# A change to a kernel

A Trainium2 kernel in raw Bass. Each change is traced through the code before it is run; then its result is given, and at the end why.

## The kernel

This version passes the check below. Parts that the changes do not touch are left out, as marked.

~~~python
from contextlib import ExitStack
import concourse.bass as bass
from concourse import mybir
ALU = mybir.AluOpType
ACT = mybir.ActivationFunctionType
AX_X = mybir.AxisListType.X
F32 = mybir.dt.float32
F32R = mybir.dt.float32r
ENG = mybir.EngineType
P = 128
BLOCK = 512
LN_EPS = 1e-5
LR = 0.01
WD = 0.01
MAX_ALR = 0.1
ADAM_EPS = 1e-8
def widths(D, E, HF):
    packs = []
    for names in ((("Wk", D), ("Wv", D), ("W1", D), ("Wlr", D), ("blr", 1), ("vectors", 7 + E * HF // D)),
                  (("W2", D), ("W2T", D), ("Wq", D), ("rW", E), ("rb", E), ("b2", D))):
        pack, first = {}, 0
        for name, width in names:
            pack[name] = (first, width)
            first += width
        packs.append((pack, first))
    return packs
def memory_and_experts(nc, x, early, late, fW1, fW2, out):
    B, S, D = x.shape
    E, H, HF = fW1.shape
    N = B * S
    T = N // P
    NB = N // BLOCK
    TB = BLOCK // P
    C = HF // P
    assert D == P and H == P and T == NB * TB
    UNITS = NB * E * C
    UB = E * C
    PIECES = 4
    GRAD_SCALE = 2.0 * MAX_ALR / D
    x_v = x.rearrange("b s d -> (b s) d").rearrange("(p t) d -> p t d", p=P)
    out_v = out.rearrange("b s d -> (b s) d").rearrange("(p t) d -> p t d", p=P)
    with ExitStack() as ctx:
        def sb(name, shape, dt=F32):
            return ctx.enter_context(nc.sbuf_tensor(name, shape, dt))
        def sem(name):
            return ctx.enter_context(nc.semaphore(name))
        bank = [ctx.enter_context(nc.psum_tensor(f"bank{i}", [P, BLOCK], F32)) for i in range(8)]
# ... lines 48 to 52 left out
        vT = sb("vT", [P, N])
        sig1 = sb("sig1", [P, N])
        s1 = sb("s1", [P, N])
        h1T = sb("h1T", [P, N])
        sig2 = sb("sig2", [P, N])
        s2 = sb("s2", [P, N])
        alrT = sb("alrT", [P, N])
        qT = sb("qT", [P, N])
        k_tok = sb("k_tok", [P, T, D])
        h1_tok = sb("h1_tok", [P, T, D])
        dz2_tok = kT[:].rearrange("p (t d) -> p t d", d=D)
        dz1_tok = h1T[:].rearrange("p (t d) -> p t d", d=D)
        hvT, dh1T = vT, vT
        dpT = alrT
        u2T, dz2T = sig2, sig2
        d2T = sig2
        u1T, dz1T = sig1, sig1
        d1T = s1
        r_sig1, r_h1T, r_sig2, rT = s1, xnT, s2, vT
        zT = alrT
        zt_tok = h1_tok
        w_pad = qT[:].rearrange("p (t d) -> p t d", d=P)
        z_hi = sb("z_hi", [P, N], F32R)
        z_lo = sb("z_lo", [P, N], F32R)
        wT = sb("wT", [P, N], F32R)
        fW_raw = sb("fW_raw", [P, E * HF])
        fW1_hi = sb("fW1_hi", [P, E * HF], F32R)
        fW1_lo = sb("fW1_lo", [P, E * HF], F32R)
        fW2_hi = sb("fW2_hi", [P, E * C * H], F32R)
        fW2_lo = sb("fW2_lo", [P, E * C * H], F32R)
        sel = sb("sel", [P, E], F32R)
        RING, SPLIT_RING = 6, 5
        dead = [tensor[:, i * BLOCK:(i + 1) * BLOCK] for tensor in (sig1, s1, sig2) for i in range(4)]
        g_buf, t_buf = dead[:RING], dead[RING:]
        oT = s2
        y_tok = xnT[:].rearrange("p (t d) -> p t d", d=D)
        hi_buf = [sb(f"hi_buf{i}", [P, BLOCK], F32R) for i in range(SPLIT_RING)]
        lo_buf = [sb(f"lo_buf{i}", [P, BLOCK], F32R) for i in range(SPLIT_RING)]
        ident = sb("ident", [P, P])
        (early_at, early_width), (late_at, late_width) = widths(D, E, HF)
        early_sb = sb("early_sb", [P, early_width])
        late_sb = sb("late_sb", [P, late_width])
        def part(pack, at, name):
            first, width = at[name]
            return pack[:, first:first + width]
        wk_sb, wv_sb, w1_sb, wlr_b, blr_b, cols = (part(early_sb, early_at, n) for n in early_at)
        w2_sb, w2T_sb, wq_sb, rw_sb, rb_b, b2_stack = (part(late_sb, late_at, n) for n in late_at)
        BK, BQ, BV, B1, B2, G, BB, FB1 = range(8)
        w1n, w2n = sb("w1n", [P, P]), sb("w2n", [P, P])
        adam_tmp = sb("adam_tmp", [P, 2, P])
        gb = sb("gb", [P, 2, NB])
        gbs = sb("gbs", [P, 2])
        gb_tmp = sb("gb_tmp", [P, 2])
        bn = sb("bn", [P, 2])
        b2_hi = sb("b2_hi", [P, H], F32R)
        b2_lo = sb("b2_lo", [P, H], F32R)
        stats = sb("stats", [P, T, 6])
        LX, LR_, L1, LZ, LY = range(5)
        mv = sb("mv", [P, 5, T, 2])
        vpe = sb("vpe", [P, 5, T])
        rstd = sb("rstd", [P, 5, T])
        shift = sb("shift", [P, 2, T])
        minus_half = sb("minus_half", [P, TB])
        ramp = sb("ramp", [P, TB, E])
        lg, ex, pr, eq, oh1, oh2 = (kT[:, i * T * E:(i + 1) * T * E].rearrange("p (t e) -> p t e", e=E)
# ... lines 118 to 129 left out
        rstd_ready = [sem(f"rstd_ready{i}") for i in range(5)]
        xn_ready, k_mm, kT_ready, v_mm, vT_ready, z1_mm, sig1_ready = (sem(n) for n in (
            "xn_ready", "k_mm", "kT_ready", "v_mm", "vT_ready", "z1_mm", "sig1_ready"))
        s1_done, h1_done, hv_done, alr_mm, alr_ready, z2_mm, sig2_ready, s2_done = (sem(n) for n in (
            "s1_done", "h1_done", "hv_done", "alr_mm", "alr_ready", "z2_mm", "sig2_ready", "s2_done"))
        e_done, u2_done, d2_done, dz2_done, dh1_mm, dh1_done, u1_done, d1_done, dz1_done = (
            sem(n) for n in ("e_done", "u2_done", "d2_done", "dz2_done", "dh1_mm", "dh1_done",
                             "u1_done", "d1_done", "dz1_done"))
        tr_mm, tr_out, q_mm, qT_ready, gw2_mm, gw1_mm, w2n_ready, w1n_ready, bn_ready = (
            sem(n) for n in ("tr_mm", "tr_out", "q_mm", "qT_ready", "gw2_mm", "gw1_mm",
                             "w2n_ready", "w1n_ready", "bn_ready"))
        rz1_mm, rsig1_ready, rh1_done, rz2_mm, rsig2_ready, r_done, r_tr = (sem(n) for n in (
            "rz1_mm", "rsig1_ready", "rh1_done", "rz2_mm", "rsig2_ready", "r_done", "r_tr"))
        x1_ready, zt_ready, zt_tr, zT_ready, zhi_done, zlo_done = (
            sem(n) for n in ("x1_ready", "zt_ready", "zt_tr",
                             "zT_ready", "zhi_done", "zlo_done"))
        lg_mm, lg_shift, ex_ready, w_ready, w_tr, wT_ready = (sem(n) for n in (
            "lg_mm", "lg_shift", "ex_ready", "w_ready", "w_tr", "wT_ready"))
        rs1_done, rs2_done, shift_ready, lg_read, dp_done = (sem(n) for n in (
            "rs1_done", "rs2_done", "shift_ready", "lg_read", "dp_done"))
        h_mm, g_done, wb_mm, t_done, hi_done, lo_done, y_mm = (sem(n) for n in (
            "h_mm", "g_done", "wb_mm", "t_done", "hi_done", "lo_done", "y_mm"))
        oT_ready, o_tr, y_ready, yn_done = (sem(n) for n in (
            "oT_ready", "o_tr", "y_ready", "yn_done"))
        TURNS = [("x", 0), ("x", 1), ("x", 2)]
        for w in range(NB + 1):
            TURNS += [turn for turn in (("dz2", w - 1), ("k", w), ("h1", w), ("dz1", w - 1), ("x", w + 3))
                      if 0 <= turn[1] < NB]
        def turn(kind, b):
            return TURNS.index((kind, b))
        WARM_UP = 24
        KEEP = (2, 4, 4, 12, 4, 6, 6, 8)
        Y_TR, Y_STATS, Y_NORM = 1, 2, 5
        ROUTER, ROUTER_STEPS, EXP, EXP_PIECES, W_TR = 0, 3, 1, 6, 11
        ROUTER_0, ROUTER_STEPS_0, EXP_0 = 3, 5, 4
        R_TR, NORM_R, RESIDUAL, NORM_Z, Z_TR, Z_LOW = 3, 5, 8, 11, 13, 14
        RZ1, RZ2 = (0, 1, 2, 0), (3, 5, 6, 2)
        H_AHEAD, WB_AHEAD, T_AHEAD, HI_AHEAD, LO_AHEAD = 5, 4, 3, 3, 2
        def tiles(b):
            return range(TB * b, TB * b + TB)
        def cut(tensor, b):
            return tensor[:, b * BLOCK:(b + 1) * BLOCK]
        def tok(tensor, b):
            return tensor[:, TB * b:TB * b + TB, :]
        def col(i):
            return cols[:, i:i + 1]
        def bank3(i):
            return bank[i][:].rearrange("p (t d) -> p t d", d=P)
        block = ctx.enter_context(nc.Block())
        @block.sync
        def _(sp):
            def load_x(b):
                sp.dma_start(tok(x_tok, b), tok(x_v, b)).then_inc(x_in[b], 16)
            load_x(0)
            sp.dma_start(early_sb[:], early).then_inc(early_in, 16)
            load_x(1)
            load_x(2)
            sp.dma_start(late_sb[:], late).then_inc(late_in, 16)
            load_x(3)
            sp.dma_start(fW_raw[:].rearrange("p (e f) -> p e f", f=HF),
                         fW1.rearrange("e h f -> h e f")).then_inc(fw1_in, 16)
            sp.wait_ge(fw_lo_done, PIECES)
            sp.dma_start(fW_raw[:].rearrange("p (e h) -> p e h", h=H),
                         fW2.rearrange("e (c f) h -> f (e c) h", f=P)).then_inc(fw2_in, 16)
            for b in range(NB):
                sp.wait_ge(yn_done, b + 1)
                sp.dma_start(tok(out_v, b), tok(x1_tok, b)).then_inc(out_done, 16)
            sp.wait_ge(out_done, 16 * NB)
        @block.gpsimd
        def _(pool):
            pool.memset(ident[:], 0.0).then_inc(zeroed, 1)
            pool.wait_ge(zeroed, 1)
            pool.affine_select(out=ident[:], in_=ident[:], compare_op=ALU.not_equal, fill=1.0, base=0,
                               pattern=[[-1, P]], channel_multiplier=1).then_inc(ident_ready, 1)
            pool.memset(minus_half[:], -0.5).then_inc(half_ready, 1)
            pool.wait_ge(half_ready, 1)
            def rsqrt(ln, b):
                pool.wait_ge(vpe_ready[ln], b + 1)
                pool.tensor_tensor(rstd[:, ln, TB * b:TB * b + TB], vpe[:, ln, TB * b:TB * b + TB],
                                   minus_half[:], ALU.pow).then_inc(rstd_ready[ln], 1)
            rsqrt(LX, 0)
            rsqrt(LX, 1)
            rsqrt(LX, 2)
            rsqrt(LX, 3)
            pool.iota(ramp[:], pattern=[[0, TB], [-1, E]], base=E, channel_multiplier=0,
                      allow_small_or_imprecise_dtypes=True).then_inc(ramp_ready, 1)
            def split_weights(layer, piece, loaded, hi, lo):
                if piece == 0:
                    pool.wait_ge(loaded, 16)
                s = slice(piece * E * HF // PIECES, (piece + 1) * E * HF // PIECES)
                pool.tensor_scalar(hi[:, s], fW_raw[:, s], 1.0, 0.0, ALU.mult, ALU.add).then_inc(fw_hi_done, 1)
                pool.wait_ge(fw_hi_done, layer * PIECES + piece + 1)
                pool.tensor_tensor(lo[:, s], fW_raw[:, s], hi[:, s].bitcast(F32),
                                   ALU.subtract).then_inc(fw_lo_done, 1)
            pieces = [(0, piece, fw1_in, fW1_hi, fW1_lo) for piece in range(PIECES)]
            pieces += [(1, piece, fw2_in, fW2_hi, fW2_lo) for piece in range(PIECES)]
            split_weights(*pieces[0])
            for w in range(NB):
                pool.wait_ge(h1_done, w + 1)
                pool.wait_ge(vT_ready, w + 1)
                pool.tensor_tensor(cut(hvT, w), cut(h1T, w), cut(vT, w), ALU.subtract).then_inc(hv_done, 1)
                split_weights(*pieces[w + 1])
                pool.wait_ge(u2_done, w + 1)
                pool.tensor_tensor(cut(d2T, w), cut(s2, w), cut(u2T, w), ALU.subtract).then_inc(d2_done, 1)
                pool.wait_ge(u1_done, w + 1)
                pool.tensor_tensor(cut(d1T, w), cut(s1, w), cut(u1T, w), ALU.subtract).then_inc(d1_done, 1)
            for piece in pieces[NB + 1:]:
                split_weights(*piece)
            pool.wait_ge(ident_ready, 1)
            pool.tensor_tensor(sel[:], ident[:, 0:E], ident[:, E:2 * E], ALU.add).then_inc(sel_ready, 1)
            pool.wait_ge(late_in, 16)
            pool.tensor_scalar(b2_hi[:], b2_stack, 1.0, 0.0, ALU.mult, ALU.add).then_inc(b2hi_done, 1)
            pool.wait_ge(b2hi_done, 1)
            pool.tensor_tensor(b2_lo[:], b2_stack, b2_hi[:].bitcast(F32),
                               ALU.subtract).then_inc(b2lo_done, 1)
            def clear_w(b):
                pool.wait_ge(rh1_done, b + 1)
                pool.memset(w_pad[:, TB * b:TB * b + TB, :], 0.0).then_inc(wpad_zero, 1)
            clear_w(0)
            clear_w(1)
            rsqrt(LR_, 0)
            clear_w(2)
            rsqrt(LZ, 0)
            rsqrt(L1, 0)
            clear_w(3)
            rsqrt(LR_, 1)
            def lo(n):
                pool.wait_ge(hi_done, n + 1)
                pool.tensor_tensor(lo_buf[n % SPLIT_RING][:], t_buf[n % RING], hi_buf[n % SPLIT_RING][:].bitcast(F32),
                                   ALU.subtract).then_inc(lo_done, 1)
            for n in range(LO_AHEAD):
                lo(n)
            rsqrt(LZ, 1)
            rsqrt(L1, 1)
            for j in range(NB):
                for i in range(UB):
                    n = j * UB + i
                    if n + LO_AHEAD < UNITS:
                        lo(n + LO_AHEAD)
                    if i == Y_STATS + 1 and j:
                        rsqrt(LY, j - 1)
                    if j + 2 < NB:
                        if i == NORM_R + 1:
                            rsqrt(LR_, j + 2)
                        if i == RESIDUAL + 2:
                            rsqrt(LZ, j + 2)
                            rsqrt(L1, j + 2)
            rsqrt(LY, NB - 1)
        @block.tensor
        def _(pe):
            def mm(out_, lhsT, rhs, start=True, stop=True):
                return pe.matmul(out_, lhsT, rhs, start=start, stop=stop)
            def transposed(kind, b, pieces):
                n = turn(kind, b)
                if n:
                    pe.wait_ge(tr_out, n)
                for i in range(TB):
                    last = pe.transpose(bank[7][:, i * P:(i + 1) * P], pieces(i), ident[:])
                last.then_inc(tr_mm, 1)
            def feature_major_x(b):
                pe.wait_ge(xn_ready, b + 1)
                transposed("x", b, lambda i: xn_tok[:, TB * b + i, :])
            def token_major(kind, source, b, ready):
                pe.wait_ge(ready, b + 1)
                transposed(kind, b, lambda i: source[:, b * BLOCK + i * P:b * BLOCK + (i + 1) * P])
            def k_product(b):
                pe.wait_ge(tr_out, turn("x", b) + 1)
                if b:
                    pe.wait_ge(kT_ready, b)
                mm(bank[1][:], wk_sb, cut(xnT, b)).then_inc(k_mm, 1)
            def q_product(b):
                pe.wait_ge(late_in, 16)
                if b:
                    pe.wait_ge(qT_ready, b)
                else:
                    pe.wait_ge(kT_ready, NB)
                mm(bank[1][:], wq_sb, cut(xnT, b)).then_inc(q_mm, 1)
            def v_product(b):
                if b:
                    pe.wait_ge(alr_ready, b)
                mm(bank[2][:], wv_sb, cut(xnT, b)).then_inc(v_mm, 1)
            def alr_product(b):
                pe.wait_ge(vT_ready, b + 1)
                mm(bank[2][:], wlr_b, cut(xnT, b)).then_inc(alr_mm, 1)
            def z1_product(b):
                pe.wait_ge(kT_ready, b + 1)
                if b:
                    pe.wait_ge(sig1_ready, b)
                    pe.wait_ge(s1_done, b)
                mm(bank[3][:], w1_sb, cut(kT, b)).then_inc(z1_mm, 1)
            def z2_product(b):
                pe.wait_ge(h1_done, b + 1)
                if b == 0:
                    pe.wait_ge(late_in, 16)
                else:
                    pe.wait_ge(sig2_ready, b)
                    pe.wait_ge(s2_done, b)
                mm(bank[5][:], w2_sb, cut(h1T, b)).then_inc(z2_mm, 1)
            def dh1_product(b):
                pe.wait_ge(dz2_done, b + 1)
                if b:
                    pe.wait_ge(dh1_done, b)
                mm(bank[6][:], w2T_sb, cut(dz2T, b)).then_inc(dh1_mm, 1)
            def gradient(into, left, right, b, kind, done):
                pe.wait_ge(tr_out, turn(kind, b) + 1)
                for t in tiles(b):
                    last = mm(into, left[:, t, :], right[:, t, :], start=(t == 0), stop=(t == T - 1))
                if b == NB - 1:
                    last.then_inc(done, 1)
            def keep_clock(scratch, count):
                for _ in range(count):
                    pe.transpose(bank[scratch][:, 0:P], ident[:], ident[:])
            pe.wait_ge(ident_ready, 1)
            keep_clock(6, WARM_UP)
            feature_major_x(0)
            pe.wait_ge(early_in, 16)
# ... lines 346 to 352 left out
            for w in range(NB + 1):
# ... lines 354 to 368 left out
                if w < NB:
                    token_major("h1", h1T, w, h1_done)
                if w + 1 < NB:
                    alr_product(w + 1)
# ... lines 373 to 380 left out
                if w:
                    gradient(bank[4][:, 0:P], k_tok, dz1_tok, w - 1, "dz1", gw1_mm)
            q_product(NB - 1)
            keep_clock(7, KEEP[0])
            def rz1_product(b):
                if b == 0:
                    pe.wait_ge(w1n_ready, 1)
                pe.wait_ge(qT_ready, NB)
                if b == NB - 1:
                    pe.wait_ge(rs1_done, 1)
                mm(bank[RZ1[b]][:], w1n[:], cut(qT, b)).then_inc(rz1_mm, 1)
            def rz2_product(b):
                pe.wait_ge(rh1_done, b + 1)
                if b == 0:
                    pe.wait_ge(w2n_ready, 1)
                    pe.wait_ge(dh1_done, NB)
                if b == NB - 1:
                    pe.wait_ge(rs1_done, 3)
                mm(bank[RZ2[b]][:], w2n[:], cut(r_h1T, b)).then_inc(rz2_mm, 1)
            def r_transpose(b):
                pe.wait_ge(r_done, b + 1)
                if b:
                    pe.wait_ge(lg_read, b)
                for i in range(TB):
                    last = pe.transpose(bank[4][:, i * P:(i + 1) * P],
                                        rT[:, b * BLOCK + i * P:b * BLOCK + (i + 1) * P], ident[:])
                last.then_inc(r_tr, 1)
            def z_transpose(b):
                pe.wait_ge(zt_ready, b + 1)
                if b:
                    pe.wait_ge(zhi_done, b)
                else:
                    pe.wait_ge(dh1_done, NB)
                for i, t in enumerate(tiles(b)):
                    last = pe.transpose(bank[7][:, i * P:(i + 1) * P], zt_tok[:, t, :], ident[:])
                last.then_inc(zt_tr, 1)
            def logits(b):
                pe.wait_ge(zT_ready, b + 1)
                pe.wait_ge(x1_ready, b + 1)
                for i, t in enumerate(tiles(b)):
                    last = mm(bank[4][:, i * E:(i + 1) * E], zT[:, t * P:(t + 1) * P], rw_sb)
                last.then_inc(lg_mm, 1)
            def w_transpose(b):
                pe.wait_ge(w_ready, b + 1)
                if b >= 2:
                    pe.wait_ge(y_ready, b - 1)
                elif b:
                    pe.wait_ge(wT_ready, b)
                for i, t in enumerate(tiles(b)):
                    last = pe.transpose(bank[5][:, i * P:(i + 1) * P], w_pad[:, t, :], ident[:])
                last.then_inc(w_tr, 1)
            rz1_product(0)
            rz1_product(1)
            keep_clock(7, KEEP[1])
            rz2_product(0)
            rz1_product(2)
            keep_clock(7, KEEP[2])
            r_transpose(0)
            rz1_product(3)
            rz2_product(1)
            rz2_product(2)
            keep_clock(7, KEEP[3])
            rz2_product(3)
            keep_clock(7, KEEP[4])
            z_transpose(0)
            pe.wait_ge(rs2_done, 3)
            logits(0)
            def product3(into, w_hi, w_lo, a_hi, a_lo, start, stop):
                mm(into, w_hi, a_hi, start=start, stop=False)
                mm(into, w_lo, a_hi, start=False, stop=False)
                return mm(into, w_hi, a_lo, start=False, stop=stop)
            def weights(n):
                j, i = divmod(n, UB)
                e = i // C
                pe.wait_ge(wT_ready, j + 1)
                if n >= 2 * C:
                    pe.wait_ge(t_done, n - C)
                mm(bank[2 + e % 2][:], sel[:, e:e + 1].to_broadcast([P, P]), cut(wT, j)).then_inc(wb_mm, 1)
            def hidden(n):
                j, i = divmod(n, UB)
                s = slice(i * P, (i + 1) * P)
                if i == 0:
                    pe.wait_ge(zhi_done, j + 1)
                    pe.wait_ge(zlo_done, j + 1)
                if n >= 2:
                    pe.wait_ge(g_done, n - 1)
                product3(bank[n % 2][:], fW1_hi[:, s], fW1_lo[:, s], cut(z_hi, j), cut(z_lo, j),
                         True, True).then_inc(h_mm, 1)
            def output(n):
                i = n % UB
                s = slice(i * H, (i + 1) * H)
                pe.wait_ge(lo_done, n + 1)
                product3(bank[6][:], fW2_hi[:, s], fW2_lo[:, s], hi_buf[n % SPLIT_RING][:], lo_buf[n % SPLIT_RING][:],
                         False, i == UB - 1).then_inc(y_mm, 1)
            def bias_term(j):
                if j:
                    pe.wait_ge(oT_ready, j)
                mm(bank[6][:], b2_hi[:], cut(wT, j), start=True, stop=False)
                mm(bank[6][:], b2_lo[:], cut(wT, j), start=False, stop=False)
            def final_transpose(b):
                pe.wait_ge(oT_ready, b + 1)
                pe.wait_ge(wT_ready, min(b + 2, NB))
                if b == NB - 1:
                    pe.wait_ge(y_ready, b)
                for i in range(TB):
                    last = pe.transpose(bank[5][:, i * P:(i + 1) * P],
                                        oT[:, b * BLOCK + i * P:b * BLOCK + (i + 1) * P], ident[:])
                last.then_inc(o_tr, 1)
            pe.wait_ge(fw_lo_done, 2 * PIECES)
            pe.wait_ge(rs1_done, NB)
            hidden(0)
            r_transpose(1)
            for n in (1, 2, 3):
                hidden(n)
                keep_clock(6, KEEP[5])
            keep_clock(6, KEEP[6])
            w_transpose(0)
            keep_clock(6, KEEP[7])
            pe.wait_ge(sel_ready, 1)
            pe.wait_ge(b2lo_done, 1)
            pe.wait_ge(rs2_done, NB)
            weights(0)
            weights(C)
            hidden(4)
            bias_term(0)
            for j in range(NB):
                for i in range(UB):
                    n = j * UB + i
                    if n + H_AHEAD < UNITS:
                        hidden(n + H_AHEAD)
                    if n + WB_AHEAD < UNITS and (n + WB_AHEAD) % C == 0:
                        weights(n + WB_AHEAD)
                    if i == 0 and j:
                        bias_term(j)
                    output(n)
                    if j == 0 and i == 1:
                        z_transpose(1)
                    if j == 0 and i == 2:
                        logits(1)
                    if i == Y_TR and j:
                        final_transpose(j - 1)
                    if i == R_TR and j + 2 < NB:
                        r_transpose(j + 2)
                    if i == Z_TR and j + 2 < NB:
                        z_transpose(j + 2)
                    if i == W_TR and j + 1 < NB:
                        w_transpose(j + 1)
                    if i == Z_TR + 1 and j + 2 < NB:
                        logits(j + 2)
            final_transpose(NB - 1)
        @block.scalar
        def _(act):
            def copy(dst, src, s, **kw):
                act.activation(dst, src, ACT.Identity, **kw).then_inc(s, 1)
            def sigmoid(b, product, source, into, bias, s):
                act.wait_ge(product, b + 1)
                act.activation(cut(into, b), source[:], ACT.Sigmoid, bias=bias).then_inc(s, 1)
            def transposed(kind, b, into):
                n = turn(kind, b)
                act.wait_ge(tr_mm, n + 1)
                act.activation(into, bank3(7), ACT.Identity).then_inc(tr_out, 1)
            def xnT_out(b):
                transposed("x", b, cut(xnT, b).rearrange("p (t d) -> p t d", d=P))
            def kT_out(b):
                act.wait_ge(k_mm, b + 1)
                copy(cut(kT, b), bank[1][:], kT_ready, bias=col(BK))
            def sig1_out(b):
                sigmoid(b, z1_mm, bank[3], sig1, col(B1), sig1_ready)
            def vT_out(b):
                act.wait_ge(v_mm, b + 1)
                copy(cut(vT, b), bank[2][:], vT_ready, bias=col(BV))
            def qT_out(b):
                act.wait_ge(q_mm, b + 1)
                copy(cut(qT, b), bank[1][:], qT_ready, bias=col(BQ))
            def alr_out(b):
                sigmoid(b, alr_mm, bank[2], alrT, blr_b, alr_ready)
            act.wait_ge(half_ready, 1)
            act.activation(gb_tmp[:, 0:1], minus_half[:, 0:1], ACT.Sigmoid).then_inc(table_ready, 1)
            xnT_out(0)
            act.wait_ge(early_in, 16)
            kT_out(0)
            xnT_out(1)
# ... lines 563 to 567 left out
            for w in range(NB + 1):
                if w:
                    transposed("dz2", w - 1, tok(dz2_tok, w - 1))
                if w < NB:
                    sigmoid(w, z2_mm, bank[5], sig2, col(B2), sig2_ready)
                if w + 1 < NB:
                    vT_out(w + 1)
                if w < NB:
                    transposed("k", w, tok(k_tok, w))
                if w == NB:
                    qT_out(1)
# ... lines 579 to 591 left out
                    qT_out(0 if w < NB else 2)
            qT_out(NB - 1)
            def rsig1_out(b):
                if b == 0:
                    act.wait_ge(bn_ready, 1)
                    act.wait_ge(dz1_done, NB)
                sigmoid(b, rz1_mm, bank[RZ1[b]], r_sig1, bn[:, 0:1], rsig1_ready)
            def rsig2_out(b):
                sigmoid(b, rz2_mm, bank[RZ2[b]], r_sig2, bn[:, 1:2], rsig2_ready)
            def zT_out(b):
                act.wait_ge(zt_tr, b + 1)
                copy(cut(zT, b), bank[7][:], zT_ready, scale=col(G), bias=col(BB))
                copy(cut(z_hi, b), bank[7][:], zhi_done, scale=col(G), bias=col(BB))
            def exponentials(b):
                act.wait_ge(lg_shift, b + 1)
                act.activation(tok(ex, b), tok(lg, b), ACT.Exp).then_inc(ex_ready, 1)
            def wT_out(b):
                act.wait_ge(w_tr, b + 1)
                copy(cut(wT, b), bank[5][:], wT_ready)
            rsig1_out(0)
            rsig1_out(1)
            rsig2_out(0)
            rsig1_out(2)
            rsig1_out(3)
            rsig2_out(1)
            rsig2_out(2)
            rsig2_out(3)
            zT_out(0)
            exponentials(0)
            def gelu(n):
                act.wait_ge(h_mm, n + 1)
                if n >= RING:
                    act.wait_ge(t_done, n - RING + 1)
                act.activation(g_buf[n % RING], bank[n % 2][:], ACT.Gelu,
                               bias=col(FB1 + n % UB)).then_inc(g_done, 1)
            def hi(n):
                act.wait_ge(t_done, n + 1)
                if n >= SPLIT_RING:
                    act.wait_ge(y_mm, n - SPLIT_RING + 1)
                copy(hi_buf[n % SPLIT_RING][:], t_buf[n % RING], hi_done)
            for n in range(4):
                gelu(n)
            wT_out(0)
            hi(0)
            hi(1)
            gelu(4)
            hi(2)
            for j in range(NB):
                for i in range(UB):
                    n = j * UB + i
                    if n + H_AHEAD < UNITS:
                        gelu(n + H_AHEAD)
                    if n + HI_AHEAD < UNITS:
                        hi(n + HI_AHEAD)
                    if j == 0 and i == 1:
                        zT_out(1)
                    if i == (EXP if j else EXP_0) and j + 1 < NB:
                        exponentials(j + 1)
                    if i == Z_TR and j + 2 < NB:
                        zT_out(j + 2)
                    if i == W_TR and j + 1 < NB:
                        wT_out(j + 1)
                act.wait_ge(y_mm, (j + 1) * UB)
                act.activation(cut(oT, j), bank[6][:], ACT.Identity).then_inc(oT_ready, 1)
        @block.vector
        def _(dve):
            steps = [0]
            def link(ins):
                steps[0] += 1
                count = steps[0]
                ins.then_inc(dve_step, 1)
                yield
                dve.wait_ge(dve_step, count)
            def run(*pieces):
                pieces = list(pieces)
                while pieces:
                    pieces = [p for p in pieces if next(p, "end") != "end"]
            def advance(pieces, count):
                for _ in range(count):
                    next(pieces, None)
            def span(b):
                return slice(TB * b, TB * b + TB)
            def statistics(ln, b, source):
                for i, t in enumerate(tiles(b)):
                    last = dve.bn_stats(stats[:, t, :], source(i, t))
                yield from link(last)
                for t in tiles(b):
                    last = dve.bn_aggr(mv[:, ln, t, :], stats[:, t, :])
                yield from link(last)
            def plus_eps(ln, b):
                dve.tensor_scalar(vpe[:, ln, span(b)], mv[:, ln, span(b), 1], LN_EPS, None,
                                  ALU.add).then_inc(vpe_ready[ln], 1)
            def normalise(ln, b, into, source, scale):
                for t in tiles(b):
                    last = dve.tensor_scalar(into[:, t, :], source[:, t, :], mv[:, ln, t, 0:1],
                                             scale[:, t:t + 1], ALU.subtract, ALU.mult)
                return last
            def x_stats(b):
                dve.wait_ge(x_in[b], 16)
                run(statistics(LX, b, lambda i, t: x_tok[:, t, :]))
                plus_eps(LX, b)
            def x_norm(b):
                dve.wait_ge(rstd_ready[LX], b + 1)
                normalise(LX, b, xn_tok, x_tok, rstd[:, LX, :]).then_inc(xn_ready, 1)
            def layer1(b):
                dve.wait_ge(sig1_ready, b + 1)
                dve.scalar_tensor_tensor(out=cut(s1, b), in0=bank[3][:], scalar=col(B1),
                                         in1=cut(sig1, b), op0=ALU.add, op1=ALU.mult).then_inc(s1_done, 1)
                dve.wait_ge(s1_done, b + 1)
                dve.tensor_tensor(cut(h1T, b), cut(s1, b), cut(kT, b), ALU.add).then_inc(h1_done, 1)
            def layer1_slope(b):
                dve.scalar_tensor_tensor(out=cut(u1T, b), in0=cut(s1, b), scalar=1.0, in1=cut(sig1, b),
                                         op0=ALU.subtract, op1=ALU.mult).then_inc(u1_done, 1)
            def layer2(b):
                dve.wait_ge(sig2_ready, b + 1)
                dve.scalar_tensor_tensor(out=cut(s2, b), in0=bank[5][:], scalar=col(B2),
                                         in1=cut(sig2, b), op0=ALU.add, op1=ALU.mult).then_inc(s2_done, 1)
                dve.wait_ge(s2_done, b + 1)
                dve.scalar_tensor_tensor(out=cut(u2T, b), in0=cut(s2, b), scalar=1.0, in1=cut(sig2, b),
                                         op0=ALU.subtract, op1=ALU.mult).then_inc(u2_done, 1)
                dve.wait_ge(hv_done, b + 1)
# ... lines 713 to 722 left out
            def layer1_back(b):
                dve.wait_ge(dh1_mm, b + 1)
                dve.tensor_tensor(cut(dh1T, b), bank[6][:], cut(dpT, b), ALU.add).then_inc(dh1_done, 1)
                dve.wait_ge(dh1_done, b + 1)
                dve.wait_ge(d1_done, b + 1)
                dve.scalar_tensor_tensor(out=cut(dz1T, b), in0=cut(dh1T, b), scalar=1.0, in1=cut(d1T, b),
                                         op0=ALU.mult, op1=ALU.mult,
                                         accum_out=gb[:, 0, b:b + 1]).then_inc(dz1_done, 1)
            def adam(new, old, g, tmp, rcp, ready):
                yield from link(dve.tensor_scalar(tmp, g, -1.0, ADAM_EPS, ALU.mult, ALU.add))
                yield from link(dve.scalar_tensor_tensor(out=tmp, in0=g, scalar=ADAM_EPS, in1=tmp, op0=ALU.add,
                                              op1=ALU.max))
                yield from link(dve.reciprocal(rcp, tmp))
                yield from link(dve.scalar_tensor_tensor(out=tmp, in0=g, scalar=-LR, in1=rcp, op0=ALU.mult, op1=ALU.mult))
                last = dve.scalar_tensor_tensor(out=new, in0=old, scalar=1.0 - LR * WD, in1=tmp,
                                                op0=ALU.mult, op1=ALU.add)
                last.then_inc(ready, 1)
# ... lines 740 to 757 left out
            dve.wait_ge(gw2_mm, 1)
            run(adam(w2n[:], w2_sb, bank[0][:, 0:P], adam_tmp[:, 0, :], adam_tmp[:, 1, :], w2n_ready))
            dve.wait_ge(dz1_done, NB)
            run(link(dve.tensor_reduce(gbs[:], gb[:], AX_X, ALU.add)))
            dve.wait_ge(w2n_ready, 1)
            dve.wait_ge(gw1_mm, 1)
            run(adam(w1n[:], w1_sb, bank[4][:, 0:P], adam_tmp[:, 0, :], adam_tmp[:, 1, :], w1n_ready),
                adam(bn[:], cols[:, B1:B1 + 2], gbs[:], gb_tmp[:], gb[:, 0, 0:2], bn_ready))
            dve.wait_ge(bn_ready, 1)
            def retrieve1(b):
                dve.wait_ge(rsig1_ready, b + 1)
                dve.scalar_tensor_tensor(out=cut(r_sig1, b), in0=bank[RZ1[b]][:], scalar=bn[:, 0:1],
                                         in1=cut(r_sig1, b), op0=ALU.add, op1=ALU.mult).then_inc(rs1_done, 1)
                dve.wait_ge(rs1_done, b + 1)
                dve.wait_ge(qT_ready, b + 1)
                dve.tensor_tensor(cut(r_h1T, b), cut(r_sig1, b), cut(qT, b), ALU.add).then_inc(rh1_done, 1)
            def retrieve2(b):
                dve.wait_ge(rsig2_ready, b + 1)
                dve.scalar_tensor_tensor(out=cut(r_sig2, b), in0=bank[RZ2[b]][:], scalar=bn[:, 1:2],
                                         in1=cut(r_sig2, b), op0=ALU.add, op1=ALU.mult).then_inc(rs2_done, 1)
                dve.wait_ge(rs2_done, b + 1)
                dve.tensor_tensor(cut(rT, b), cut(r_sig2, b), cut(r_h1T, b), ALU.add).then_inc(r_done, 1)
            def norm_r(b):
                dve.wait_ge(r_tr, b + 1)
                yield from statistics(LR_, b, lambda i, t: bank[4][:, i * P:(i + 1) * P])
                plus_eps(LR_, b)
            def residual(b):
                dve.wait_ge(rstd_ready[LR_], b + 1)
                for i, t in enumerate(tiles(b)):
                    last = dve.scalar_tensor_tensor(out=x1_tok[:, t, :], in0=bank[4][:, i * P:(i + 1) * P],
                                                    scalar=rstd[:, LR_, t:t + 1], in1=x_tok[:, t, :],
                                                    op0=ALU.mult, op1=ALU.add)
                last.then_inc(x1_ready, 1)
                dve.tensor_tensor(shift[:, 0, span(b)], mv[:, LR_, span(b), 0], rstd[:, LR_, span(b)],
                                  ALU.mult).then_inc(shift_ready, 1)
                yield
                dve.wait_ge(x1_ready, b + 1)
                yield from statistics(L1, b, lambda i, t: x1_tok[:, t, :])
                dve.tensor_scalar(vpe[:, LZ, span(b)], mv[:, L1, span(b), 1], 1.0 + LN_EPS, LN_EPS * LN_EPS,
                                  ALU.mult, ALU.add).then_inc(vpe_ready[LZ], 1)
                plus_eps(L1, b)
            def norm_z(b):
                dve.wait_ge(rstd_ready[LZ], b + 1)
                normalise(L1, b, zt_tok, x1_tok, rstd[:, LZ, :]).then_inc(zt_ready, 1)
            def z_low(b):
                dve.wait_ge(zhi_done, b + 1)
                dve.tensor_tensor(cut(z_lo, b), cut(zT, b), cut(z_hi, b).bitcast(F32),
                                  ALU.subtract).then_inc(zlo_done, 1)
            def wide(v):
                return v.unsqueeze(2).to_broadcast([P, TB, E])
            def small(i, b):
                return red[:, i, span(b)]
            MX, SM, RS, M1, F1, M2, F2, DN = range(8)
            def first_largest(b, source, most, rank, onehot):
                yield from link(dve.tensor_reduce(small(most, b), source, AX_X, ALU.max))
                yield from link(dve.tensor_tensor(tok(eq, b), source, wide(small(most, b)), ALU.is_equal))
                yield from link(dve.tensor_tensor(tok(eq, b), tok(eq, b), ramp[:], ALU.mult))
                yield from link(dve.tensor_reduce(small(rank, b), tok(eq, b), AX_X, ALU.max))
                yield from link(dve.tensor_tensor(tok(onehot, b), tok(eq, b), wide(small(rank, b)),
                                                  ALU.is_equal))
            def router(b):
                if b == 0:
                    dve.wait_ge(ramp_ready, 1)
                dve.wait_ge(lg_mm, b + 1)
                dve.tensor_tensor(tok(lg, b), bank[4][:, 0:TB * E].rearrange("p (t e) -> p t e", e=E),
                                  rb_b.unsqueeze(1).to_broadcast([P, TB, E]), ALU.add).then_inc(lg_read, 1)
                yield
                dve.wait_ge(lg_read, b + 1)
                yield from link(dve.tensor_reduce(small(MX, b), tok(lg, b), AX_X, ALU.max))
                dve.tensor_tensor(tok(lg, b), tok(lg, b), wide(small(MX, b)),
                                  ALU.subtract).then_inc(lg_shift, 1)
                for _ in range(EXP_PIECES if b else 1):
                    yield
                dve.wait_ge(ex_ready, b + 1)
                yield from link(dve.tensor_reduce(small(SM, b), tok(ex, b), AX_X, ALU.add))
                yield from link(dve.reciprocal(small(RS, b), small(SM, b)))
                yield from link(dve.tensor_tensor(tok(pr, b), tok(ex, b), wide(small(RS, b)), ALU.mult))
                yield from first_largest(b, tok(pr, b), M1, F1, oh1)
                yield from link(dve.scalar_tensor_tensor(out=tok(ex, b), in0=tok(oh1, b), scalar=-2.0,
                                                         in1=tok(pr, b), op0=ALU.mult, op1=ALU.add))
                yield from first_largest(b, tok(ex, b), M2, F2, oh2)
                dve.tensor_tensor(tok(oh1, b), tok(oh1, b), tok(oh2, b), ALU.add)
                yield from link(dve.tensor_tensor(small(DN, b), small(M1, b), small(M2, b), ALU.add))
                dve.tensor_tensor(tok(oh1, b), tok(oh1, b), tok(pr, b), ALU.mult)
                yield from link(dve.tensor_scalar(small(DN, b), small(DN, b), 1e-8, None, ALU.max))
                yield from link(dve.reciprocal(small(RS, b), small(DN, b)))
                yield from link(dve.tensor_tensor(tok(pr, b), tok(oh1, b), wide(small(RS, b)), ALU.mult))
                yield from link(dve.tensor_copy(tok(w_hi, b), tok(pr, b)))
                dve.wait_ge(wpad_zero, b + 1)
                dve.tensor_copy(w_pad[:, TB * b:TB * b + TB, 0:E], tok(w_hi, b).bitcast(F32))
                dve.tensor_tensor(w_pad[:, TB * b:TB * b + TB, E:2 * E], tok(pr, b),
                                  tok(w_hi, b).bitcast(F32), ALU.subtract).then_inc(w_ready, 1)
            def weigh(n):
                dve.wait_ge(g_done, n + 1)
                if n % C == 0:
                    dve.wait_ge(wb_mm, n // C + 1)
                if n >= RING:
                    dve.wait_ge(lo_done, n - RING + 1)
                dve.tensor_tensor(t_buf[n % RING], g_buf[n % RING], bank[2 + n // C % 2][:],
                                  ALU.mult).then_inc(t_done, 1)
            def y_stats(b):
                dve.wait_ge(o_tr, b + 1)
                dve.wait_ge(rstd_ready[L1], b + 1)
                for i, t in enumerate(tiles(b)):
                    last = dve.scalar_tensor_tensor(out=y_tok[:, t, :], in0=x1_tok[:, t, :],
                                                    scalar=rstd[:, L1, t:t + 1],
                                                    in1=bank[5][:, i * P:(i + 1) * P],
                                                    op0=ALU.mult, op1=ALU.add)
                last.then_inc(y_ready, 1)
                yield
                dve.wait_ge(y_ready, b + 1)
                yield from statistics(LY, b, lambda i, t: y_tok[:, t, :])
                plus_eps(LY, b)
            def y_norm(b):
                dve.wait_ge(rstd_ready[LY], b + 1)
                dve.wait_ge(shift_ready, b + 1)
                yield from link(dve.scalar_tensor_tensor(out=shift[:, 1, span(b)], in0=mv[:, LY, span(b), 0],
                                                         scalar=-1.0, in1=rstd[:, LY, span(b)],
                                                         op0=ALU.mult, op1=ALU.mult))
                yield from link(dve.tensor_tensor(shift[:, 1, span(b)], shift[:, 1, span(b)],
                                                  shift[:, 0, span(b)], ALU.subtract))
                for t in tiles(b):
                    last = dve.tensor_scalar(y_tok[:, t, :], y_tok[:, t, :], rstd[:, LY, t:t + 1],
                                             shift[:, 1, t:t + 1], ALU.mult, ALU.add)
                yield from link(last)
                dve.tensor_tensor(tok(x1_tok, b), tok(x1_tok, b), tok(y_tok, b), ALU.add).then_inc(yn_done, 1)
            retrieve1(0)
            retrieve1(1)
            retrieve2(0)
            retrieve1(2)
            run(norm_r(0))
            run(residual(0))
            retrieve1(3)
            norm_z(0)
            retrieve2(1)
            retrieve2(2)
            z_low(0)
            routing = router(0)
            advance(routing, 4)
            retrieve2(3)
            run(routing)
            run(norm_r(1))
            weigh(0)
            weigh(1)
            run(residual(1))
            weigh(2)
            for j in range(NB):
                result_stats, result = y_stats(j - 1), y_norm(j - 1)
                routing = router(j + 1)
                r_stats, x1 = norm_r(j + 2), residual(j + 2)
                for i in range(UB):
                    n = j * UB + i
                    if n + T_AHEAD < UNITS:
                        weigh(n + T_AHEAD)
                    if j:
                        if i >= Y_STATS:
                            advance(result_stats, 2)
                        if i >= Y_NORM:
                            advance(result, 2)
                    if j == 0 and i == 0:
                        norm_z(1)
                    if j == 0 and i == 2:
                        z_low(1)
                    if j + 1 < NB and i >= (ROUTER if j else ROUTER_0):
                        advance(routing, (ROUTER_STEPS if j else ROUTER_STEPS_0) if i < W_TR - 1 else UB * UB)
                    if j + 2 < NB:
                        if i >= NORM_R:
                            advance(r_stats, 2)
                        if i >= RESIDUAL:
                            advance(x1, 2)
                        if i == NORM_Z:
                            norm_z(j + 2)
                        if i == Z_LOW:
                            z_low(j + 2)
            run(y_stats(NB - 1))
            run(y_norm(NB - 1))
_OUTS = [((8, 256, 128), 'float32')]
def kernel(**inputs):
# ... lines 936 to 940 left out
    E, D, HF = a["ffn_W1"].shape
# ... lines 942 to 953 left out
    for name, value in (("x", a["attn_x"]), ("early", early), ("late", late), ("fW1", a["ffn_W1"]),
# ... lines 955 to 957 left out
        args.append(nc.dram_tensor(f"in_{name}_dram", value.shape, _mybir.dt.from_np(value.dtype),
                                   kind="ExternalInput").ap())
    for i, (shape, dtype) in enumerate(_OUTS):
        dt = _mybir.dt.from_np(_np.dtype(dtype))
        args.append(nc.dram_tensor(f"out_{i}_dram", shape, dt, kind="ExternalOutput").ap())
    memory_and_experts(nc, *args)
    r = _run(nc, [arrays], core_ids=[0])
    return r.results[0]["out_0_dram"]
~~~

## The check

Each version is built for the chip and then run in the instruction-level simulator with its race detector on. The run must end, and the outputs must be finite and agree with the reference within bounds. A version can fail by a data race, a semaphore race, a deadlock, NaN or inf, wrong values, a read of memory that it has not written, or a refusal by the build. The simulator fills memory that was never written with NaN and refuses most reads of bytes that still belong to an earlier tile.

## Change 1, to the kernel above

~~~diff
--- before.py
+++ after.py
@@ -81,9 +81,11 @@
         fW2_hi = sb("fW2_hi", [P, E * C * H], F32R)
         fW2_lo = sb("fW2_lo", [P, E * C * H], F32R)
         sel = sb("sel", [P, E], F32R)
-        RING, SPLIT_RING = 6, 5
-        dead = [tensor[:, i * BLOCK:(i + 1) * BLOCK] for tensor in (sig1, s1, sig2) for i in range(4)]
-        g_buf, t_buf = dead[:RING], dead[RING:]
+        def buffers(*tensors):
+            return [tensor[:, i * BLOCK:(i + 1) * BLOCK] for tensor in tensors for i in range(NB)]
+        g_buf = buffers(sig1, h1T, k_tok[:].rearrange("p t d -> p (t d)"))
+        t_buf = buffers(s1, sig2)
+        G_RING, T_RING, SPLIT_RING = len(g_buf), len(t_buf), 5
         oT = s2
         y_tok = xnT[:].rearrange("p (t d) -> p t d", d=D)
         hi_buf = [sb(f"hi_buf{i}", [P, BLOCK], F32R) for i in range(SPLIT_RING)]
@@ -158,13 +160,13 @@
         def turn(kind, b):
             return TURNS.index((kind, b))
         WARM_UP = 24
-        KEEP = (2, 4, 4, 12, 4, 6, 6, 8)
+        KEEP = (8, 10, 8, 34, 2, 2, 0, 6)
         Y_TR, Y_STATS, Y_NORM = 1, 2, 5
-        ROUTER, ROUTER_STEPS, EXP, EXP_PIECES, W_TR = 0, 3, 1, 6, 11
+        ROUTER, ROUTER_STEPS, EXP, EXP_PIECES, W_TR = 0, 3, 1, 6, 10
         ROUTER_0, ROUTER_STEPS_0, EXP_0 = 3, 5, 4
         R_TR, NORM_R, RESIDUAL, NORM_Z, Z_TR, Z_LOW = 3, 5, 8, 11, 13, 14
         RZ1, RZ2 = (0, 1, 2, 0), (3, 5, 6, 2)
-        H_AHEAD, WB_AHEAD, T_AHEAD, HI_AHEAD, LO_AHEAD = 5, 4, 3, 3, 2
+        H_AHEAD, WB_AHEAD, T_AHEAD, HI_AHEAD, LO_AHEAD = 10, 5, 4, 4, 3
         def tiles(b):
             return range(TB * b, TB * b + TB)
         def cut(tensor, b):
@@ -255,11 +257,12 @@
             rsqrt(LR_, 1)
             def lo(n):
                 pool.wait_ge(hi_done, n + 1)
-                pool.tensor_tensor(lo_buf[n % SPLIT_RING][:], t_buf[n % RING], hi_buf[n % SPLIT_RING][:].bitcast(F32),
+                pool.tensor_tensor(lo_buf[n % SPLIT_RING][:], t_buf[n % T_RING], hi_buf[n % SPLIT_RING][:].bitcast(F32),
                                    ALU.subtract).then_inc(lo_done, 1)
-            for n in range(LO_AHEAD):
-                lo(n)
+            lo(0)
+            lo(1)
             rsqrt(LZ, 1)
+            lo(2)
             rsqrt(L1, 1)
             for j in range(NB):
                 for i in range(UB):
@@ -444,6 +447,7 @@
             keep_clock(7, KEEP[4])
             z_transpose(0)
             pe.wait_ge(rs2_done, 3)
+            keep_clock(6, 6)
             logits(0)
             def product3(into, w_hi, w_lo, a_hi, a_lo, start, stop):
                 mm(into, w_hi, a_hi, start=start, stop=False)
@@ -490,19 +494,19 @@
             pe.wait_ge(rs1_done, NB)
             hidden(0)
             r_transpose(1)
-            for n in (1, 2, 3):
+            for n in range(1, H_AHEAD):
                 hidden(n)
-                keep_clock(6, KEEP[5])
+                if n < 3:
+                    keep_clock(6, KEEP[5])
             keep_clock(6, KEEP[6])
             w_transpose(0)
             keep_clock(6, KEEP[7])
             pe.wait_ge(sel_ready, 1)
             pe.wait_ge(b2lo_done, 1)
             pe.wait_ge(rs2_done, NB)
-            weights(0)
-            weights(C)
-            hidden(4)
             bias_term(0)
+            for n in range(0, WB_AHEAD, C):
+                weights(n)
             for j in range(NB):
                 for i in range(UB):
                     n = j * UB + i
@@ -620,22 +624,20 @@
             exponentials(0)
             def gelu(n):
                 act.wait_ge(h_mm, n + 1)
-                if n >= RING:
-                    act.wait_ge(t_done, n - RING + 1)
-                act.activation(g_buf[n % RING], bank[n % 2][:], ACT.Gelu,
+                if n >= G_RING:
+                    act.wait_ge(t_done, n - G_RING + 1)
+                act.activation(g_buf[n % G_RING], bank[n % 2][:], ACT.Gelu,
                                bias=col(FB1 + n % UB)).then_inc(g_done, 1)
             def hi(n):
                 act.wait_ge(t_done, n + 1)
                 if n >= SPLIT_RING:
                     act.wait_ge(y_mm, n - SPLIT_RING + 1)
-                copy(hi_buf[n % SPLIT_RING][:], t_buf[n % RING], hi_done)
-            for n in range(4):
+                copy(hi_buf[n % SPLIT_RING][:], t_buf[n % T_RING], hi_done)
+            for n in range(H_AHEAD):
                 gelu(n)
             wT_out(0)
-            hi(0)
-            hi(1)
-            gelu(4)
-            hi(2)
+            for n in range(HI_AHEAD):
+                hi(n)
             for j in range(NB):
                 for i in range(UB):
                     n = j * UB + i
@@ -851,9 +853,9 @@
                 dve.wait_ge(g_done, n + 1)
                 if n % C == 0:
                     dve.wait_ge(wb_mm, n // C + 1)
-                if n >= RING:
-                    dve.wait_ge(lo_done, n - RING + 1)
-                dve.tensor_tensor(t_buf[n % RING], g_buf[n % RING], bank[2 + n // C % 2][:],
+                if n >= T_RING:
+                    dve.wait_ge(lo_done, n - T_RING + 1)
+                dve.tensor_tensor(t_buf[n % T_RING], g_buf[n % G_RING], bank[2 + n // C % 2][:],
                                   ALU.mult).then_inc(t_done, 1)
             def y_stats(b):
                 dve.wait_ge(o_tr, b + 1)
@@ -897,10 +899,14 @@
             retrieve2(3)
             run(routing)
             run(norm_r(1))
+            x1 = residual(1)
             weigh(0)
             weigh(1)
-            run(residual(1))
+            advance(x1, 1)
             weigh(2)
+            advance(x1, 1)
+            weigh(3)
+            run(x1)
             for j in range(NB):
                 result_stats, result = y_stats(j - 1), y_norm(j - 1)
                 routing = router(j + 1)
~~~

### Trace

1. The hunks in order.
- Rings: `g_buf` becomes the four blocks each of `sig1`, `h1T` and `k_tok`. `t_buf` becomes those of `s1` and `sig2`. The single `RING` is split into `G_RING` and `T_RING`.
- Constants: `KEEP`, `W_TR` 11 to 10, and the aheads 5,4,3,3,2 to 10,5,4,4,3.
- Pool: `lo` indexes `T_RING`. The order becomes `lo(0)`, `lo(1)`, `rsqrt(LZ, 1)`, `lo(2)`, `rsqrt(L1, 1)`.
- PE: `keep_clock(6, 6)` before `logits(0)`.
- PE prologue: hidden 1..9, then `bias_term(0)`, then `weights(n)`. Previously `weights(0)`, `weights(C)` and `hidden(4)` came before `bias_term(0)`.
- ACT: `gelu` and `hi` use the new rings. Ten gelus, `wT_out(0)`, four `hi`.
- DVE: `weigh` uses the new rings, and `residual(1)` is interleaved with weigh 0..3.

2. Sizes. The output (8, 256, 128) gives N = 2048, T = 16, NB = 4, TB = 4. The old prologue issued units 0 and C, then unit 4 at n = 0, so C = 2 fits the wb_mm count. `Z_LOW` = 14 and the stage layout suggest UB = 16, E = 8. `G_RING` = 12 and `T_RING` = 8. No SBUF tensor is added.

3. Are the new ring bytes dead? `h1T` holds `dz1_tok`, and `k_tok` is read with it by the gradient. Gradient 3 raises `gw1_mm`. DVE waits on it before the adam steps that raise `bn_ready`, and ACT waits `bn_ready` in `rsig1_out(0)`, before any gelu. `gelu(4)` into `h1T` and `gelu(8)` into `k_tok` are therefore ordered. `zt_tok` is `h1_tok`, a different tensor.

4. `sig1` held `dz1T`, which PE transposes before `hidden(0)`, and `s1` is also `r_sig1`. The last read of `r_sig1` is the add raising `rh1_done` in `retrieve1(3)`. `rz2_product(3)` waits `rh1_done` 4 before `hidden(0)` on PE, so `gelu(3)` and then `weigh(3)` come later through `h_mm` and `g_done`. `sig2` held `dz2T`, last read by the `dz2` transposes on PE. DVE waited `gw2_mm`, which a later PE matmul raises. `s1` held `d1T`, read by the DVE op that raises `dz1_done`, which DVE waits for at 4. `r_sig2` is `s2`, so `t_buf` does not touch it.

5. Ring reuse. `gelu(12)` overwrites slot 0 after `t_done` 1, which is `weigh(0)`, its reader. `gelu(63)` waits `t_done` 52, the reader of unit 51, the previous user of its slot. `weigh(8)` waits `lo_done` 1; `lo(0)` itself waited `hi_done` 1, so both readers of t slot 0 are finished. `weigh(63)` waits `lo_done` 56, unit 55. `hi(5)` waits `y_mm` 1, and `output(0)` waited `lo_done` 1, so the split buffers are covered too.

6. PSUM for hidden and weights. `hidden(9)` waits `g_done` 8, which frees bank 1 from unit 7. `weights(4)` waits `t_done` 2, freeing bank 2. `weights(6)` is issued at n = 1 and waits `t_done` 4. For the last trip, n + 5 = 62 is issued at n = 57 and waits `t_done` 60. No repeated or missing group: the prologue does 0, 2, 4 and the loop starts at 6.

7. Can the prologue deadlock? PE runs hidden 0..9, needing only gelus 0..7, and no gelu below 12 waits on `t_done`. `weights(4)` needs `weigh(1)`, whose `wb_mm` 1 is already issued. On DVE, the first step of `x1` needs `rstd_ready[LR_]` 2. Pool issues `rsqrt(LR_, 1)` before `lo(0)`, and `norm_r(1)` has run. `weigh(3)` follows `advance(x1, 1)`, which only leaves the statistics link pending; `run(x1)` then waits `dve_step` and finishes. Pool's `rsqrt(LZ, 1)` gets its value there, and ACT `hi(3)` gets `t_done` 4. No cycle appears.

8. Steady state. `hidden(16)` at i = 6 needs `zhi_done` and `zlo_done` 2, from `z_transpose(1)` and `zT_out(1)` at i = 1, and `z_low(1)` at i = 2. `weights(16)` at i = 11 needs `wT_ready` 2. `w_transpose(1)` is issued at i = 10, `wT_out(1)` at i = 10 on ACT, and the routing is drained on DVE at i = 9. `weigh(16)` comes at i = 12. These follow a consistent order.

9. `keep_clock(6, 6)` writes bank 6, which held `rz2_product(2)`. The preceding `pe.wait_ge(rs2_done, 3)` covers the DVE read, and that read followed the ACT sigmoid. The later clock keepers on bank 6 come before `bias_term(0)`, whose start=True overwrites.

10. Who orders `bias_term(0)` after `wT`? Its body is `if j: pe.wait_ge(oT_ready, j)` and then `mm(bank[6][:], b2_hi[:], cut(wT, j), ...)`. For j = 0 it has no wait at all. Block 0 of `wT` is written only by ACT: `act.wait_ge(w_tr, b + 1)` then `copy(cut(wT, b), bank[5][:], wT_ready)`. In the old order, `weights(0)` executed `pe.wait_ge(wT_ready, j + 1)` just ahead on the same queue, and that wait protected the bias product.

11. Do the waits now ahead of it imply the copy? After `w_transpose(0)` raises `w_tr`, PE does `keep_clock(6, KEEP[7])` with six transposes, then waits `sel_ready`, `b2lo_done` and `rs2_done` NB. The first two come from Pool, `rs2_done` from DVE's `retrieve2(3)`. None follows `wT_out(0)`. Clock transposes only occupy time. Both hidden-related waits (`g_done` up to 8) also precede `wT_out(0)` on ACT. So the PE read of `wT[:, 0:512]` and the ACT write are unordered.

12. Could another symptom come first? `wT` has its own allocation and this is its first write, so an early matmul would take unwritten bytes. That depends on whether ACT finishes within six transposes. The missing edge exists on every schedule. Later calls are safe: `bias_term(1)` follows `weights(16)`, which waited `wT_ready` 2.

13. Weighing. Rings, banks and the deadlock candidates close. One fault remains: moving `bias_term(0)` above `weights(0)` removes its only `wT_ready` wait. The race detector should report an unordered ACT write and PE read of `wT`. An unwritten read is the second, timing-dependent form.

Verdict before the run: it fails with a data race (chance of passing: 4 in 100).

### Result

The version failed with a data race.

~~~text
RaceCondition: Single-core race (core 0)
WRITE(wT) without proper synchronization with prior op READ(wT) which is PE instruction #302, but this WRITE is only synchronized with PE instructions through #294.
Prior Instruction I-755 :  PE Matmult out=[dt.float32@bank6_set:[[512, 128], [1, 512]]] in=[dt.float32r@wT_set:[[2048, 128], [1, 512]], dt.float32r@b2_lo_set:[[128, 128], [1, 128]]] start_tensor_calc=False stop_tensor_calc=False tile_size=(128, 128) tile_position=(0, 0) 
Current Instruction I-1565 : ACT Activation wait:S[w_tr]>=1 out=[dt.float32r@wT_set:[[2048, 128], [1, 512]]] in=[dt.float32@bank5_set:[[512, 128], [1, 512]], 0, 1, 0] func=ActivationFunctionType.Identity  update:S[wT_ready]++1
~~~

## Trying a fix

Steps 10 and 11 found this. The prior READ(wT), PE #302 with b2_lo, is the second matmul of bias_term(0); the WRITE waiting S[w_tr]>=1 is wT_out(0), synchronized with PE only through #294. bias_term needs its own wT_ready wait; the new prologue order can stay.

~~~diff
--- before.py
+++ after.py
@@ -478,4 +478,5 @@
                          False, i == UB - 1).then_inc(y_mm, 1)
             def bias_term(j):
+                pe.wait_ge(wT_ready, j + 1)
                 if j:
                     pe.wait_ge(oT_ready, j)
~~~

Both bias products now follow the ACT copy of their own block. wT_out(0) needs only w_transpose(0), issued earlier on PE, and ten gelus, whose products are issued too, so no cycle forms. For j above 0, weights(16j) already waited for the same count, and copy j + 2 follows a later w_transpose. The remaining risk is a fault in the larger rings or aheads that the race hid; the recount of their waits shows none. Chance of passing: 90 in 100.

The patched version passed the check.

The pass confirms that the added `pe.wait_ge(wT_ready, j + 1)` closes the race without a deadlock in the simulator; the patched version was not run on a chip. It cures the fault and gives up no part of the change, only the freedom to issue the bias products before the copy. The forecast's `weights(16j)` rests on UB = 16, which the trace inferred without the values of E and HF. For later blocks the wait is redundant if that holds.

## Why change 1 failed

The rule that decides the case: when two engines touch the same bytes and at least one of them writes, semaphores must order the two accesses, directly or through a chain of waits. Queue order on one engine alone does not order another engine's accesses. Before the change, `weights(0)` stood ahead of `bias_term(0)` on the PE queue, and its wait protected both bias products. The Trainium skill's architecture overview says that engines run in parallel and synchronize only through semaphores, so a chip could feed unwritten or old `wT` bytes into bank 6.

The trace in hindsight. Step 10 decided it, with step 11 showing that none of the remaining PE waits follows `wT_out(0)`. The result settles the doubt in step 12 about which access came first: in the reported order the PE read preceded the ACT write. The message does not show whether NaN would then have appeared in the output. The value UB = 16 in step 2, and with it the last-trip numbers in steps 5 and 6 and the unit-16 numbers in steps 8 and 12, is a guess, because the printed lines do not give the values of E and HF. Step 4 on the last readers of `dz2T` also leans on partly left-out lines. The patched version keeps the new rings, aheads, prologue order and interleaving and passes, which supports the closures of steps 3 to 9 in the simulator only.

To carry over. When calls are reordered on one engine's queue, list the semaphore waits inside each call that moves later. For each call that moves earlier, check that its operands do not rely on one of those waits, above all where its own wait is skipped at the first index.
